# A change to a kernel

A Trainium2 kernel in Tile. Each change is traced through the code before it is run; then its result is given, and at the end why.

## The inputs

From the reference program:

~~~python
kernel_name = 'mk_adaln_attn_ffn_d1_seqx_r4_c226a1'
~~~

The reference program's inputs, by name, type and shape:

~~~text
x: float32 [8, 512, 256]
cond_1024: float32 [8, 256]
L0_cond_gate_w: float32 [768, 4]
L0_cond_gate_b: float32 [4]
L0_cond_time_w: float32 [256, 8]
L0_cond_time_b: float32 [8]
L0_cond_ew1: float32 [4, 256, 1024]
L0_cond_eb1: float32 [4, 1024]
L0_cond_ew2: float32 [4, 1024, 256]
L0_cond_eb2: float32 [4, 256]
L0_cond_sw1: float32 [256, 1024]
L0_cond_sb1: float32 [1024]
L0_cond_sw2: float32 [1024, 256]
L0_cond_sb2: float32 [256]
L0_attn_Wq: float32 [256, 512]
L0_attn_Wk: float32 [256, 512]
L0_attn_Wv: float32 [256, 512]
L0_attn_betas: float32 [1, 8, 1, 64]
L0_attn_Wo: float32 [512, 256]
L0_cond2_w_q: float32 [256, 256]
L0_cond2_b_q: float32 [256]
L0_cond2_w_k: float32 [256, 256]
L0_cond2_b_k: float32 [256]
L0_cond2_w_v: float32 [256, 256]
L0_cond2_b_v: float32 [256]
L0_cond2_w_o: float32 [256, 256]
L0_cond2_b_o: float32 [256]
L0_cond2_w_f1: float32 [256, 1024]
L0_cond2_b_f1: float32 [1024]
L0_cond2_w_f2: float32 [1024, 256]
L0_cond2_b_f2: float32 [256]
L0_cond2_w_ada: float32 [256, 1536]
L0_cond2_b_ada: float32 [1536]
L0_ffn_wqkv: float32 [2, 256, 1536]
L0_ffn_q_scale: float32 [2, 64]
L0_ffn_k_scale: float32 [2, 64]
L0_ffn_wo: float32 [2, 512, 256]
L0_ffn_ln_g: float32 [2, 256]
L0_ffn_ln_b: float32 [2, 256]
L0_ffn_w1: float32 [2, 256, 1364]
L0_ffn_b1: float32 [2, 1364]
L0_ffn_w2: float32 [2, 682, 256]
L0_ffn_b2: float32 [2, 256]
~~~

## The kernel

This version passes the check below. Parts that the changes do not touch are left out, as marked.

~~~python
import math
from contextlib import ExitStack
import numpy as np
import concourse.bass as bass
import concourse.tile as tile
from concourse import mybir
from concourse.masks import make_identity
from concourse._compat import with_exitstack
F32 = mybir.dt.float32
BF16 = mybir.dt.bfloat16
AF = mybir.ActivationFunctionType
ALU = mybir.AluOpType
AX = mybir.AxisListType
PSUM = bass.MemoryType.PSUM
P = 128
NB, SEQ, DIM = 8, 512, 256
NT = SEQ // P
NE, HID = 4, 1024
TOPK = 2
NFC = HID // P
HEAD, WRIST = SEQ // 3, 2 * (SEQ // 3)
AH, ADK, NSEG = 8, 64, 8
CH, CHD = 16, 16
LH, LDK = 8, 64
GHID = int(DIM * 4 * 2 / 3)
# ... lines 26 to 29 left out
BETA_RATIO = _beta(CHD / 2, 0.5) / _beta(DIM / 2, 0.5)
EPS = 1e-7
MAX_TANH = float(np.float32(1.0 - 1e-5))
MAX_LEN = math.atanh(MAX_TANH)
E_ROW = 4 * HID + NFC
C_BF1 = 0
C_LAYER = C_BF1 + NFC
LAYER_COLS = 4 + 2 * NGC
N_COLS = C_LAYER + 2 * LAYER_COLS
class Core:
    def __init__(self, tc):
        self.tc, self.nc = tc, tc.nc
    def mm(self, out, lhsT, rhs, start=True, stop=True):
        self.nc.tensor.matmul(out, lhsT=lhsT, rhs=rhs, start=start, stop=stop)
    def tr(self, out, in_):
        n = in_.shape[0]
        self.nc.tensor.transpose(out, in_, self.ident[:n, :n])
HOLD = "hold"
def pipeline(tasks):
    tasks, live, hold = iter(tasks), [], False
    while True:
        if not hold:
            live += [t for t in [next(tasks, None)] if t is not None]
        if not live:
            return
        said = [(t, next(t, StopIteration)) for t in live]
        live = [t for t, r in said if r is not StopIteration]
        hold = any(r is HOLD for _, r in said)
# ... lines 58 to 65 stand in the diff
    make_identity(nc, k.ident)
    nc.vector.memset(k.ones, 1.0)
    nc.vector.memset(k.mhalf, -0.5)
    k.cols = pool.tile([P, N_COLS], F32, name="cols")
def load_x(k, A):
    for b in range(NB):
        eng = k.nc.sync if b % 2 == 0 else k.nc.scalar
        eng.dma_start(
            out=k.X[:, b * NT : (b + 1) * NT, :],
            in_=A["x"][b].rearrange("(t p) d -> p t d", p=P),
# ... lines 76 to 82 stand in the diff
    with tc.tile_pool(name="c0", bufs=1, side="right") as p, tc.tile_pool(
        name="c0ps", bufs=1, space=PSUM
    ) as ps:
        cond = p.tile([NB, DIM], F32, name="cond")
        gsum = p.tile([P, NT, 3], F32, name="gsum")
        gw = p.tile([P, 3, 2, NE], F32, name="gw")
# ... lines 89 to 94 stand in the diff
            (gsum, "cst_gsum"),
            (gw, "gate_w"),
            (tw, "time_w"),
            (rows, "rows0"),
# ... lines 99 to 101 left out
        ):
            nc.gpsimd.dma_start(out=t, in_=A[n])
        sil = p.tile([NB, DIM], F32, name="sil")
        nc.scalar.activation(sil, cond, AF.Silu)
        cT_ps = ps.tile([P, 2, 2, NB], F32, name="cT_ps")
        for kc in range(2):
            k.tr(cT_ps[:, 0, kc, :], cond[:, kc * P : (kc + 1) * P])
            k.tr(cT_ps[:, 1, kc, :], sil[:, kc * P : (kc + 1) * P])
        cT = p.tile([P, 2, 2, NB], F32, name="cT")
        nc.vector.tensor_copy(cT, cT_ps)
        for i in range(3):
            ada_ps = ps.tile([NB, 2 * DIM], F32, name="ada_ps", tag="ada", bufs=2)
            sl = slice(i * 2 * DIM, (i + 1) * 2 * DIM)
# ... lines 115 to 124 stand in the diff
                for t in range(NT):
                    k.mm(
                        agg_ps[:, kc, b, :],
                        k.X[:, b * NT + t, kc * P : (kc + 1) * P],
# ... lines 129 to 134 left out
        mod_ps = ps.tile([NB, 3 * NE], F32, name="mod_ps")
        for i in range(6):
            k.mm(mod_ps[:, :NE], agg[:, i % 2, i // 2, :], gw[:, i // 2, i % 2, :], i == 0, False)
        k.mm(mod_ps[:, :NE], k.ones[:1, :NB], rows[:, :NE], False, True)
        for kc in range(2):
            k.mm(mod_ps[:, NE:], cT[:, 1, kc, :], tw[:, kc, :], kc == 0, False)
        k.mm(mod_ps[:, NE:], k.ones[:1, :NB], rows[:, NE : 3 * NE], False, True)
# ... lines 142 to 144 left out
        nc.vector.scalar_tensor_tensor(
            lg, mod[:, NE : 2 * NE], 1.0, mod[:, :NE], ALU.add, ALU.mult
# ... lines 147 to 150 left out
        sc = p.tile([NB, NE], F32, name="sc")
        nc.scalar.activation(sc, lg, AF.Exp, bias=st[:, 0:1])
# ... lines 153 to 203 left out
def mixture(k, A, wS, pw, eb2, mask5):
    nc, tc = k.nc, k.tc
    with tc.tile_pool(name="a", bufs=2, side="right") as p, tc.tile_pool(
        name="aps", bufs=1, space=PSUM
    ) as ps:
        ones = p.tile([P, SEQ], F32, name="ones_row", bufs=1)
# ... lines 210 to 229 left out
                tp = ps.tile([P, SEQ], F32, tag="tp", name="tp", bufs=1)
# ... lines 231 to 236 left out
            py = [ps.tile([P, SEQ], F32, tag="py", name="py", bufs=4) for _ in range(2)]
# ... lines 238 to 272 left out
def memory_attention(k, wB, betas):
# ... lines 274 to 279 left out
    with tc.tile_pool(name="b", bufs=2) as p, tc.tile_pool(
        name="bps", bufs=2, space=PSUM
    ) as ps:
        gate = p.tile([P, 2, AH * ADK], F32, name="gate", bufs=1)
# ... lines 284 to 296 left out
        T = {}
        def big(name):
            return ps.tile([P, 1024], F32, tag="big", name=name, bufs=3)
        def small(name):
            return ps.tile([P, 512], F32, tag="small", name=name, bufs=2)
# ... lines 302 to 306 left out
        def project(b):
            qT = p.tile([P, np_, SEQ], F32, tag="qT", name="qT", bufs=1)
            kT = p.tile([P, np_, SEQ], F32, tag="kT", name="kT", bufs=1)
# ... lines 310 to 314 left out
            def flip(pair, skT):
                tp = small("skt")
                for t in range(NT):
                    k.tr(tp[:, t * P : (t + 1) * P], skT[:, t * P : (t + 1) * P])
                nc.scalar.copy(
                    sk[:, :, pair * P : (pair + 1) * P], tp.rearrange("p (t f) -> p t f", t=NT)
                )
            for pair in range(np_):
                f = slice(pair * P, (pair + 1) * P)
                for w, dst in ((wk, kT), (wq, qT)):
                    pp = small("proj")
# ... lines 326 to 336 left out
            for t in range(NT):
                pp = small("projv")
                for kc in range(2):
                    k.mm(pp, xT[:, kc, t * P : (t + 1) * P], wv[:, kc, :], kc == 0, kc == 1)
                v2 = pp.rearrange("p (a h d) -> p a h d", a=np_, h=2)
# ... lines 342 to 369 left out
        def attend(b, t):
            qT, kT, sqT = T[b]
            sc = big("sc").rearrange("p (h q) -> p h q", h=2)[:, :, : np_ * 64]
            sc = sc.rearrange("p h (a j) -> p h a j", a=np_)
# ... lines 374 to 416 left out
            nc.scalar.copy(prT[:, :4], tp[:, :4])
            nc.scalar.copy(prT[:, 4:], tp[:, 4:])
            yield
            dot = big("dot").rearrange("p (h j) -> p h j", h=AH)
            for h in range(AH):
                k.mm(dot[:, h, :65], prT[:, h, :], v1[b % 2][:, t, h, :])
# ... lines 423 to 425 left out
            nc.vector.tensor_mul(
                d, dot[:, :, :64], rl.unsqueeze(2).to_broadcast([P, AH, 64])
# ... lines 428 to 433 left out
            for c in range(4):
                k.tr(tp[:, c * P : (c + 1) * P], att[:, c * P : (c + 1) * P])
            nc.vector.tensor_copy(attT, tp.rearrange("p (c t) -> p c t", c=4))
            yield
            o = small("o")[:, :DIM]
            for c in range(4):
# ... lines 440 to 445 stand in the diff
                for t in range(NT):
                    yield attend(b, t)
        pipeline(tasks())
def rsqrt(nc, x, y, t):
    bits = lambda a: a.bitcast(mybir.dt.int32)
    nc.vector.tensor_scalar(bits(y), bits(x), -0.5, float(0x5F3759DF), ALU.mult, ALU.add)
    for _ in range(3):
        nc.vector.tensor_mul(t, x, y)
# ... lines 454 to 464 stand in the diff
        nc.vector.tensor_scalar_max(c, n2, EPS * EPS)
        if w <= NT:
            nc.gpsimd.tensor_tensor(r, c, self.k.mhalf.to_broadcast([P, w]), ALU.pow)
        else:
            rsqrt(nc, c, r, self.new(w, f"{tag}t"))
        return c, r
    def length(self, n2, tag):
        c, r = self.inverse(n2, tag)
# ... lines 473 to 481 stand in the diff
        n, r = self.length(n2, "lg")
        y, y2, a, b, m, s = (self.new(w, f"log{i}") for i in range(6))
        nc.vector.tensor_scalar_min(y, n, MAX_TANH)
        nc.scalar.activation(a, y, AF.Ln, bias=1.0, scale=1.0)
        nc.scalar.activation(b, y, AF.Ln, bias=1.0, scale=-1.0)
        nc.vector.tensor_sub(a, a, b)
        nc.vector.tensor_mul(y2, y, y)
        nc.vector.tensor_scalar(s, y2, 1.0 / 11, 1.0 / 9, ALU.mult, ALU.add)
        for d in (7, 5, 3, 1):
            nc.vector.tensor_mul(s, s, y2)
            nc.vector.tensor_scalar_add(s, s, 1.0 / d)
        nc.vector.tensor_mul(s, s, y)
        nc.vector.tensor_scalar(m, y, 0.2, None, ALU.is_lt)
        nc.vector.scalar_tensor_tensor(s, a, -0.5, s, ALU.mult, ALU.add)
        nc.vector.tensor_mul(s, s, m)
        nc.vector.scalar_tensor_tensor(s, a, 0.5, s, ALU.mult, ALU.add)
        nc.vector.tensor_mul(s, s, r)
        return s
def hyperbolic(k, wC, rows):
    nc, tc = k.nc, k.tc
    D = DIM
    wqkv = wC[:, : 6 * D].rearrange("p (c f) -> p c f", c=2)
    wo = wC[:, 6 * D : 8 * D].rearrange("p (c f) -> p c f", c=2)
    w1 = wC[:, 8 * D : 16 * D].rearrange("p (c f) -> p c f", c=2)
    w2 = wC[:, 16 * D :].rearrange("p (c f) -> p c f", c=NFC)
    b_qkv, b_o, b_f2 = rows[:, : 3 * D], rows[:, 3 * D : 4 * D], rows[:, 4 * D :]
    nq = CH // 4
# ... lines 509 to 542 stand in the diff
            g = nm.log(x2)
            a = nm.new(NT, "ln_a")
            r = nm.new(NT, "ln_r")
            nc.vector.tensor_mul(a, g, g)
            nc.vector.tensor_mul(a, a, var)
# ... lines 548 to 554 stand in the diff
                    v[:, t, :], xs[t], mean[:, t : t + 1], r[:, t : t + 1], ALU.subtract, ALU.mult
                )
# ... lines 557 to 566 stand in the diff
                tp = gen("flip")
# ... lines 568 to 584 stand in the diff
            nc.vector.tensor_mul(n3, n3, a2)
            n, r = nm.length(n3, "j_l")
            nc.scalar.activation(s, n, AF.Tanh)
            nc.vector.tensor_mul(s, s, r)
            nc.vector.tensor_mul(s, s, f)
            nc.vector.tensor_mul(n3, s, s)
            nc.vector.tensor_mul(n3, n3, a2)
            nc.vector.tensor_mul(xa, xa, s)
            nc.vector.tensor_scalar(e, xa, 2.0, 1.0, ALU.mult, ALU.add)
            nc.vector.tensor_scalar(cb, x2, -1.0, 1.0, ALU.mult, ALU.add)
            nc.vector.tensor_mul(cb, cb, s)
            nc.vector.tensor_mul(s, x2, n3)
            nc.vector.tensor_add(s, s, e)
            nc.vector.tensor_scalar_max(s, s, EPS)
            nc.vector.reciprocal(s, s)
# ... lines 600 to 623 stand in the diff
                    pp = gen("qkv")[:, : hi - lo]
                    for kc in range(2):
                        k.mm(pp, vT[:, kc, t * P : (t + 1) * P], wqkv[:, kc, lo:hi], kc == 0, kc == 1)
# ... lines 627 to 681 stand in the diff
                    )
# ... lines 683 to 703 stand in the diff
                        s = ps.tile([P, 2, SEQ], F32, tag="s", name="s", bufs=2)
# ... lines 705 to 734 stand in the diff
            nc.vector.reduce_sum(o2, h2.rearrange("p (t h) -> p t h", h=CH), AX.X)
# ... lines 736 to 764 stand in the diff
                for kc in range(2):
                    k.mm(pp, w1[:, kc, fc * P : (fc + 1) * P], vT[:, kc, :], kc == 0, kc == 1)
# ... lines 767 to 816 stand in the diff
    I, D = LH * LDK, DIM
    tail = GHID - (NGC - 1) * P
    with tc.tile_pool(name="d", bufs=1) as p, tc.tile_pool(
        name="dsm", bufs=2
    ) as sm, tc.tile_pool(name="dps", bufs=1, space=PSUM) as ps:
        win32 = p.tile([P, 2 * P], F32, tag="scl", name="win32")
        nc.gpsimd.dma_start(out=win32, in_=A["cst_win"])
# ... lines 824 to 827 left out
        nc.vector.tensor_copy(identb, k.ident)
        W, S = {}, {}
        def big(name):
            return ps.tile([P, 1024], F32, tag="big", name=name, bufs=3)
        def small(name):
            return ps.tile([P, 512], F32, tag="small", name=name, bufs=2)
        def load_attention(l):
            wqkv = p.tile([P, 2, 3 * I], F32, tag="wqkv", name="wqkv")
            nc.sync.dma_start(out=wqkv, in_=A["w_qkv"][l].rearrange("p (c f) -> p c f", c=2))
            wo = p.tile([P, 4, D], F32, tag="wo", name="wo", bufs=2)
            nc.scalar.dma_start(
                out=wo, in_=A["w_d"][l][:, : 4 * D].rearrange("p (c f) -> p c f", c=4)
            )
            rot = p.tile([P, NT, 4 * LDK], F32, tag="rot", name="rot")
            nc.gpsimd.dma_start(out=rot, in_=A["cst_rot"].rearrange("p t a b d -> p t (a b d)"))
            scl = p.tile([P, 4 * LDK], F32, tag="scl", name="scl")
            nc.gpsimd.dma_start(out=scl, in_=A["qk_scale"][l].to_broadcast([P, 4 * LDK]))
# ... lines 845 to 848 left out
        def load_ffn(l):
            w = p.tile([P, 4 * GHID + NGC * D], F32, tag="w12", name="w12")
            nc.sync.dma_start(out=w, in_=A["w_d"][l][:, 4 * D :])
            b2 = p.tile([P, D], F32, tag="b2", name="b2", bufs=2)
            nc.scalar.dma_start(out=b2, in_=A["rows_d"][l].to_broadcast([P, D]))
# ... lines 854 to 856 left out
        def project(l, b):
            wqkv, rot = W["qkv", l], W["rot", l]
            hT = p.tile([P, 2, SEQ + 1], F32, tag="hT", name="hT")
            nc.gpsimd.memset(hT[:, 1, 0:1], 0.0)
            for kc in range(2):
                tp = small("hTp")
# ... lines 863 to 869 stand in the diff
            qkT = p.tile([P, 2 * np_, SEQ], F32, tag="qkT", name="qkT")
            v = p.tile([P, NT, I], F32, tag="v", name="v", bufs=2)
            S[l, b] = qkT, v
            todo = []
            def flip(t, qk):
                tp = big("qkTp").rearrange("p (c t) -> p c t", c=2 * np_)
                for c in range(2 * np_):
                    k.tr(tp[:, c, :], qk[:, c * P : (c + 1) * P])
                nc.scalar.copy(qkT[:, :np_, t * P : (t + 1) * P], tp[:, :np_])
                nc.vector.tensor_copy(qkT[:, np_:, t * P : (t + 1) * P], tp[:, np_:])
            def tmp(name):
                return p.tile([P, 2 * I], F32, tag="tmp", name=name, bufs=3)
            heads = lambda a: a.rearrange("p (s h d) -> p s h d", s=2, h=LH)
            for t in range(NT):
                pp = big("qk")
                pv = small("v")
                for i, o in enumerate((pp[:, :I], pp[:, I:], pv)):
                    for kc in range(2):
                        k.mm(
# ... lines 889 to 897 left out
                sq = tmp("sq")
# ... lines 899 to 929 left out
        def attend(l, b, t):
            qkT, v = S[l, b]
# ... lines 932 to 937 left out
            for half in range(2):
                sc = big("sc").rearrange("p (h a j) -> p h a j", h=2, a=2)[:, :, :, : nw * P]
# ... lines 940 to 959 left out
                for a in range(2):
                    pair = 2 * half + a
                    for h in range(2):
                        nc.scalar.activation(
# ... lines 964 to 966 left out
                            bias=nmx[:, pair, h : h + 1],
                            accum_out=l_sum[:, pair, h : h + 1],
# ... lines 969 to 972 left out
            for half in range(nw):
# ... lines 974 to 976 left out
                dst = prT[:, half * LH : (half + 1) * LH]
                nc.vector.tensor_copy(dst[:, :4], tp[:, :4])
                nc.scalar.copy(dst[:, 4:], tp[:, 4:])
            rl = sm.tile([P, LH], F32, tag="rl", name="rl")
# ... lines 981 to 983 left out
            for h in range(LH):
                for w in range(nw):
                    k.mm(
# ... lines 987 to 993 left out
            nc.vector.tensor_mul(o, po, rl.unsqueeze(2).to_broadcast([P, LH, LDK]))
# ... lines 995 to 997 left out
            oT = p.tile([P, 4, P], F32, tag="oT", name="oT")
            for c in range(4):
                k.tr(tp[:, c * P : (c + 1) * P], o[:, c * P : (c + 1) * P])
            nc.vector.tensor_copy(oT, tp.rearrange("p (c t) -> p c t", c=4))
            yield
# ... lines 1003 to 1017 stand in the diff
            bn = sm.tile([P, NT, 2, 6], F32, tag="bn", name="bn")
            mv = sm.tile([P, NT, 2], F32, tag="mv", name="mv")
            for t in range(NT):
                nc.vector.bn_stats(bn[:, t, 0, :], y[:, t, :P])
                nc.vector.bn_stats(bn[:, t, 1, :], h[:, t, P:])
                nc.vector.bn_aggr(mv[:, t, :], bn[:, t])
            rs = sm.tile([P, 2, NT], F32, tag="rs", name="rs")
            nc.vector.tensor_scalar_add(rs[:, 0, :], mv[:, :, 1], 1e-5)
            nc.gpsimd.tensor_tensor(
                rs[:, 1, :], rs[:, 0, :], k.mhalf.to_broadcast([P, NT]), ALU.pow
            )
            for t in range(NT):
                for o, i in ((h[:, t, :P], y[:, t, :P]), (h[:, t, P:], h[:, t, P:])):
                    nc.vector.tensor_scalar(
                        o, i, mv[:, t, 0:1], rs[:, 1, t : t + 1], ALU.subtract, ALU.mult
# ... lines 1033 to 1035 left out
            for kc in range(2):
                tp = small("hnTp")
                for t in range(NT):
                    k.tr(tp[:, t * P : (t + 1) * P], h[:, t, kc * P : (kc + 1) * P])
# ... lines 1040 to 1044 left out
            for c in range(NGC):
                n = P if c < NGC - 1 else tail
                pp = big("ag")
                for i in range(2):
                    lo = i * GHID + c * P
                    for kc in range(2):
                        k.mm(
                            pp[:n, i * SEQ : (i + 1) * SEQ],
                            w1[:, kc, lo : lo + n],
# ... lines 1054 to 1058 left out
                nc.scalar.activation(
                    gl[:n], pp[:n, SEQ:], AF.Gelu, bias=cols(4 + NGC + c, n)
                )
                nc.vector.scalar_tensor_tensor(
                    g[:n, c, :], pp[:n, :SEQ], cols(4 + c, n), gl[:n], ALU.add, ALU.mult
# ... lines 1064 to 1066 left out
            for t in range(NT):
                pp = small("w2")[:, :D]
                for c in range(NGC):
                    n = P if c < NGC - 1 else tail
                    k.mm(
                        pp, g[:n, c, t * P : (t + 1) * P], w2[:n, c, :], c == 0, c == NGC - 1
                    )
# ... lines 1074 to 1083 stand in the diff
                load_ffn(1)
        def tasks():
            last = None
            for l in range(2):
# ... lines 1088 to 1094 left out
            yield iter((HOLD,) * 4)
            yield ffn(*last)
        load_attention(0)
        load_ffn(0)
        pipeline(tasks())
@with_exitstack
# ... lines 1101 to 1109 stand in the diff
                eb2 = pa.tile([NE + 1, DIM], F32, name="eb2")
                mask5 = pa.tile([NE + 1, SEQ], F32, name="mask5")
                for i, (lo, hi) in enumerate(((0, 2 * HID), (2 * HID, E_ROW))):
                    eng = nc.scalar if i % 2 else nc.sync
                    eng.dma_start(out=wS[:, lo:hi], in_=A["w_s"][:, lo:hi])
                conditioning(k, A, gate)
                nc.gpsimd.dma_start(out=eb2, in_=A["eb2"])
                nc.gpsimd.dma_start(out=mask5, in_=A["cst_mask5"])
                wB = pb.tile([P, 4096], F32, name="wB")
                betas = pb.tile([P, AH * ADK], F32, name="betas")
                nc.sync.dma_start(out=wB, in_=A["w_b"])
# ... lines 1121 to 1135 stand in the diff
    c = -(-r // P)
    out = np.zeros((c * P, n), w.dtype)
    out[:r] = w
    return out.reshape(c, P, n).transpose(1, 0, 2).reshape(P, c * n)
def _col(v):
    return _rows(v[:, None])
def _shape_constants():
    f32 = np.float32
    c = {}
    tok = np.arange(SEQ)
    hp = (tok < HEAD) | (tok >= WRIST)
    wp = tok >= HEAD
    g = np.stack([np.full(SEQ, 1 / SEQ), hp / hp.sum(), wp / wp.sum()], -1).astype(f32)
    c["cst_gsum"] = g.reshape(NT, P, 3).transpose(1, 0, 2)
    m = np.ones((NE + 1, SEQ), f32)
# ... lines 1151 to 1159 left out
    sc = ((half + 0.4 * LDK) / (1.4 * LDK)) ** ((t - SEQ // 2) / (P // 2))
# ... lines 1161 to 1221 left out
def kernel(**inputs):
# ... lines 1223 to 1225 left out
    arrays, A = {}, {}
    for n, a in _pack({n: np.asarray(v) for n, v in inputs.items()}).items():
        arrays[f"in_{n}_dram"] = a
        A[n] = nc.dram_tensor(
# ... lines 1230 to 1236 left out
~~~

## The check

Each version is built for the chip and then run in the instruction-level simulator with its race detector on. The run must end, and the outputs must be finite and agree with the reference within bounds. A version can fail by a data race, a semaphore race, a deadlock, NaN or inf, wrong values, a read of memory that it has not written, or a refusal by the build. The simulator fills memory that was never written with NaN and refuses most reads of bytes that still belong to an earlier tile. Tile gives a tile its slot at its first write; tiles of one tag take their slots in the order in which the code first writes them, while other ready work may be reordered; a deadlock over slots is found when the kernel is built. The race detector takes semaphore waits and drains, with what follows from them, as order. Queue order serves between TensorE's matmuls and transposes, except in the row-tile case below; on another engine it does not order a compute instruction's write after an earlier compute instruction's read, whatever the distance. It also counts as data races, when nothing orders them, two engines on one PSUM bank and 32-partition quadrant, reads included; two matmuls from different row tiles of one tiling mode into one bank and quadrant; and two Pool instructions in which different Q7 cores both read or both write the same 16 partitions, the cores being counted from each operand's start partition. A wait on an engine's compute instruction covers its earlier compute instructions. Most reads of SBUF or PSUM bytes last written under another tensor's name are refused, padding included.

## Change 1, to the kernel above

~~~diff
--- before.py
+++ after.py
@@ -58,8 +58,6 @@
 def persistent(k, pool):
     nc = k.nc
     k.X = pool.tile([P, NB * NT, DIM], F32, name="X")
-    k.Y = pool.tile([P, NB * NT, DIM], F32, name="Y")
-    k.ccT = k.Y.rearrange("p t d -> p (t d)").rearrange("p (b c n) -> p b c n", b=NB, c=2)
     k.ident = pool.tile([P, P], F32, name="ident")
     k.ones = pool.tile([NB, P], F32, name="ones")
     k.mhalf = pool.tile([P, 1], F32, name="mhalf")
@@ -76,7 +74,6 @@
         )
 def conditioning(k, A, gate):
     nc, tc = k.nc, k.tc
-    k.ada8 = gate.tile([NB, 6 * DIM], F32, name="ada8")
     k.pick = gate.tile([P, NB, TOPK, 4], F32, name="pick")
     k.erow = gate.tile([P, NB, TOPK], mybir.dt.int32, name="erow")
     k.w5T = gate.tile([NE + 1, NB], F32, name="w5T")
@@ -89,6 +86,7 @@
         tw = p.tile([P, 2, 2 * NE], F32, name="tw")
         rows = p.tile([1, 3 * NE + 6 * DIM], F32, name="rows0")
         wada = p.tile([P, 2, 6 * DIM], F32, name="wada")
+        ada8 = p.tile([NB, 6 * DIM], F32, name="ada8")
         num = p.tile([P, NE + 1], F32, name="num")
         for t, n in (
             (cond, "cond"),
@@ -115,10 +113,11 @@
             for kc in range(2):
                 k.mm(ada_ps, cT[:, 0, kc, :], wada[:, kc, sl], kc == 0, False)
             k.mm(ada_ps, k.ones[:1, :NB], rows[:, 3 * NE :][:, sl], False, True)
-            nc.vector.tensor_copy(k.ada8[:, sl], ada_ps)
+            nc.vector.tensor_copy(ada8[:, sl], ada_ps)
         for c in (1, 4):
             sl = slice(c * DIM, (c + 1) * DIM)
-            nc.vector.tensor_scalar_add(k.ada8[:, sl], k.ada8[:, sl], 1.0)
+            nc.vector.tensor_scalar_add(ada8[:, sl], ada8[:, sl], 1.0)
+        nc.sync.dma_start(out=k.ada, in_=ada8)
         agg_ps = ps.tile([P, 2, NB, 3], F32, name="agg_ps")
         for b in range(NB):
             for kc in range(2):
@@ -440,6 +439,7 @@
                 k.mm(o, attT[:, c, :], wo[:, c, :], c == 0, c == 3)
             x = k.X[:, b * NT + t, :]
             nc.vector.tensor_add(x, x, o)
+            nc.sync.dma_start(out=k.x1[b, t * P : (t + 1) * P, :], in_=x)
         def tasks():
             for b in range(NB):
                 yield project(b)
@@ -454,11 +454,11 @@
         nc.vector.scalar_tensor_tensor(t, t, -0.5, y, ALU.mult, ALU.mult)
         nc.vector.scalar_tensor_tensor(y, t, 1.5, y, ALU.add, ALU.mult)
 class Norms:
-    def __init__(self, k, pool):
-        self.k, self.pool = k, pool
+    def __init__(self, k, pool, name):
+        self.k, self.pool, self.name = k, pool, name
     def new(self, n, tag):
-        bufs = 1 if n > NT * CH else 2
-        return self.pool.tile([P, n], F32, tag=f"{tag}{n}", name=tag, bufs=bufs)
+        bufs = 1 if n > 3 * NT else 2
+        return self.pool.tile([P, n], F32, tag=f"{self.name}_{tag}{n}", name=tag, bufs=bufs)
     def inverse(self, n2, tag):
         nc, w = self.k.nc, n2.shape[1]
         c, r = self.new(w, f"{tag}c"), self.new(w, f"{tag}r")
@@ -473,9 +473,9 @@
         n = self.new(n2.shape[1], f"{tag}n")
         self.k.nc.vector.tensor_mul(n, c, r)
         return n, r
-    def shorten(self, n2, tag="sh"):
+    def shorten(self, n2, by=1.0, tag="sh"):
         _, r = self.inverse(n2, tag)
-        self.k.nc.vector.tensor_scalar(r, r, MAX_LEN, 1.0, ALU.mult, ALU.min)
+        self.k.nc.vector.tensor_scalar(r, r, MAX_LEN * by, by, ALU.mult, ALU.min)
         return r
     def log(self, n2):
         nc, w = self.k.nc, n2.shape[1]
@@ -509,34 +509,38 @@
     with tc.tile_pool(name="c", bufs=1, side="right") as p, tc.tile_pool(
         name="csm", bufs=2, side="right"
     ) as sm, tc.tile_pool(name="cps", bufs=1, space=PSUM) as ps:
-        nm = Norms(k, sm)
-        qk_tok = p.tile([P, 2, CH, 32], F32, name="qk_tok")
-        v_aug = p.tile([P, NT, CH, 32], F32, name="v_aug")
-        nc.gpsimd.memset(qk_tok, 0.0)
-        nc.gpsimd.memset(v_aug, 0.0)
-        nc.gpsimd.memset(v_aug[:, :, :, CHD : CHD + 1], 1.0)
+        qk_tok = [p.tile([P, 2, NT, 4, 32], F32, name=f"qk_tok{i}") for i in range(2)]
+        v_aug = [p.tile([P, NT, 4, 32], F32, name=f"v_aug{i}") for i in range(4)]
+        for i, t in enumerate(v_aug):
+            nc.gpsimd.memset(t, 0.0)
+            nc.gpsimd.memset(t[:, :, :, CHD : CHD + 1], 1.0)
+            if i < 2:
+                nc.vector.memset(qk_tok[i], 0.0)
         ones = p.tile([P, 1], F32, name="ones_col")
         nc.gpsimd.memset(ones, 1.0)
-        S = {}
+        S, Q = {}, {}
+        norms = {n: Norms(k, sm, n) for n in ("b", "m", "e")}
         def gen(name):
-            return ps.tile([P, 512], F32, tag="gen", name=name, bufs=2)
+            return ps.tile([P, 512], F32, tag="gen", name=name, bufs=3)
         def ada_rows(b, lo, n, tag):
-            hot = sm.tile([NB, P], F32, tag="hot", name="hot")
-            nc.vector.tensor_scalar_mul(hot, k.ones, k.ident[:NB, b : b + 1])
             out = p.tile([P, n, D], F32, tag=tag, name=tag)
-            for i in range(0, n, 2):
-                pp = gen("adab")
-                k.mm(pp, hot, k.ada8[:, (lo + i) * D : (lo + i + 2) * D])
-                nc.scalar.copy(out[:, i : i + 2, :], pp.rearrange("p (c d) -> p c d", c=2))
+            nc.sync.dma_start(
+                out=out.rearrange("p n d -> p (n d)"),
+                in_=k.ada[b : b + 1, lo * D : (lo + n) * D].to_broadcast([P, n * D]),
+            )
             return out
-        def modulated(xs, sh, sc):
-            bn = sm.tile([P, NT, 6], F32, tag="bn", name="bn")
-            mv = sm.tile([P, NT, 2], F32, tag="mv", name="mv")
+        def square_sum(src, out):
+            junk = p.tile([P, D], F32, tag="junk", name="junk", bufs=2)
+            nc.scalar.activation(junk, src, AF.Square, accum_out=out)
+        def modulated(nm, xs, sh, sc, v):
+            bn, mv = nm.new(NT * 6, "bn"), nm.new(NT * 2, "mv")
+            bn = bn.rearrange("p (t c) -> p t c", t=NT)
+            mv = mv.rearrange("p (t c) -> p t c", t=NT)
             for t in range(NT):
                 nc.vector.bn_stats(bn[:, t, :], xs[t])
                 nc.vector.bn_aggr(mv[:, t, :], bn[:, t, :])
             mean, var = mv[:, :, 0], mv[:, :, 1]
-            x2 = sm.tile([P, NT], F32, tag="x2", name="x2", bufs=4)
+            x2 = sm.tile([P, NT], F32, tag=f"{nm.name}_x2", name="x2", bufs=4)
             nc.vector.tensor_mul(x2, mean, mean)
             nc.vector.tensor_add(x2, x2, var)
             nc.vector.tensor_scalar_mul(x2, x2, float(D))
@@ -548,7 +552,7 @@
             nc.vector.tensor_scalar_add(a, a, 1e-6)
             nc.gpsimd.tensor_tensor(r, a, k.mhalf.to_broadcast([P, NT]), ALU.pow)
             nc.vector.tensor_mul(r, r, g)
-            v = p.tile([P, NT, D], F32, tag="v", name="v")
+            yield
             v2 = nm.new(NT, "v2")
             for t in range(NT):
                 nc.vector.tensor_scalar(
@@ -557,10 +561,9 @@
                 nc.gpsimd.tensor_mul(v[:, t, :], v[:, t, :], sc)
                 nc.gpsimd.tensor_add(v[:, t, :], v[:, t, :], sh)
                 square_sum(v[:, t, :], v2[:, t : t + 1])
-            return v, v2, x2
-        def square_sum(src, out):
-            junk = p.tile([P, D], F32, tag="junk", name="junk", bufs=2)
-            nc.scalar.activation(junk, src, AF.Square, accum_out=out)
+                if t % 2:
+                    yield
+            return v2, x2
         def flip(src, tag):
             out = p.tile([P, 2, SEQ], F32, tag=tag, name=tag)
             for kc in range(2):
@@ -568,17 +571,19 @@
                 for t in range(NT):
                     k.tr(tp[:, t * P : (t + 1) * P], src[:, t, kc * P : (kc + 1) * P])
                 nc.vector.tensor_copy(out[:, kc, :], tp)
+                yield
             return out
-        def joined(xs, x2, u, gate, ys):
-            u2, a2, xa = (nm.new(NT, f"j_{i}") for i in ("u2", "a2", "xa"))
-            for t in range(NT):
-                square_sum(u[:, t, :], u2[:, t : t + 1])
-                nc.gpsimd.tensor_mul(u[:, t, :], u[:, t, :], gate)
-                square_sum(u[:, t, :], a2[:, t : t + 1])
-                junk = p.tile([P, D], F32, tag="junkv", name="junkv")
-                nc.vector.tensor_mul(junk, u[:, t, :], xs[t])
-                nc.vector.reduce_sum(xa[:, t : t + 1], junk, AX.X)
-            yield
+        def sums(nm, t, xs, u, gate, acc):
+            u2, a2, xa = acc
+            square_sum(u[:, t, :], u2[:, t : t + 1])
+            nc.gpsimd.tensor_mul(u[:, t, :], u[:, t, :], gate)
+            square_sum(u[:, t, :], a2[:, t : t + 1])
+            junk = p.tile([P, D], F32, tag="junkv", name="junkv")
+            nc.vector.scalar_tensor_tensor(
+                junk, u[:, t, :], 1.0, xs[t], ALU.mult, ALU.mult, accum_out=xa[:, t : t + 1]
+            )
+        def joined(nm, xs, x2, u, acc):
+            u2, a2, xa = acc
             f = nm.shorten(u2)
             n3, s, e, cb = (nm.new(NT, f"j_{i}") for i in ("n3", "s", "e", "cb"))
             nc.vector.tensor_mul(n3, f, f)
@@ -600,24 +605,28 @@
             nc.vector.tensor_mul(cb, cb, s)
             nc.vector.tensor_add(e, e, n3)
             nc.vector.tensor_mul(e, e, s)
-            for t in range(NT):
-                nc.vector.tensor_scalar_mul(ys[t], xs[t], e[:, t : t + 1])
+            yield
+            for t in range(NT):
+                nc.scalar.activation(xs[t], xs[t], AF.Copy, scale=e[:, t : t + 1])
                 nc.vector.scalar_tensor_tensor(
-                    ys[t], u[:, t, :], cb[:, t : t + 1], ys[t], ALU.mult, ALU.add
-                )
+                    xs[t], u[:, t, :], cb[:, t : t + 1], xs[t], ALU.mult, ALU.add
+                )
+                if t % 2:
+                    yield
         def head_sums(src, out):
             sq = p.tile([P, src.shape[1]], F32, tag="sq", name="sq")
             nc.scalar.activation(sq, src, AF.Square)
             nc.vector.reduce_sum(out, sq.rearrange("p (h d) -> p h d", d=CHD), AX.X)
-        def before(b):
-            xs = [k.X[:, b * NT + t, :] for t in range(NT)]
+        def tiles(b):
+            return [k.X[:, b * NT + t, :] for t in range(NT)]
+        def begin(b):
+            nm = norms["b"]
             rows = ada_rows(b, 0, 2, "ada_a")
-            v, v2, x2 = modulated(xs, rows[:, 0, :], rows[:, 1, :])
-            yield
-            vT = flip(v, "vT")
+            v = p.tile([P, NT, D], F32, tag="v_b", name="v")
+            v2, x2 = yield from modulated(nm, tiles(b), rows[:, 0, :], rows[:, 1, :], v)
             f = nm.shorten(v2)
-            yield
-            u = p.tile([P, NT, 3 * D], F32, tag="wide", name="u")
+            vT = yield from flip(v, "vT_b")
+            u = p.tile([P, NT, 3 * D], F32, tag="u_b", name="u", bufs=2)
             h2 = nm.new(NT * 48, "h2")
             for t in range(NT):
                 for lo, hi in ((0, 512), (512, 768)):
@@ -627,55 +636,53 @@
                     nc.vector.scalar_tensor_tensor(
                         u[:, t, lo:hi], pp, f[:, t : t + 1], b_qkv[:, lo:hi], ALU.mult, ALU.add
                     )
+                    yield
                 head_sums(u[:, t, :], h2[:, t * 48 : (t + 1) * 48])
-                yield
             u2 = nm.new(NT * 3, "u2")
             nc.vector.reduce_sum(u2, h2.rearrange("p (s h) -> p s h", h=CH), AX.X)
-            cf = nm.new(NT * 3, "cf")
-            nc.vector.tensor_scalar_mul(cf, nm.shorten(u2), BETA_RATIO)
+            cf = nm.shorten(u2, BETA_RATIO)
             c2 = nm.new(NT * 3, "c2")
             nc.vector.tensor_mul(c2, cf, cf)
             h3 = h2.rearrange("p (s h) -> p s h", h=CH)
             wide = lambda a: a.unsqueeze(2).to_broadcast([P, NT * 3, CH])
             nc.vector.tensor_mul(h3, h3, wide(c2))
+            yield
             fh = nm.shorten(h2)
             fh3 = fh.rearrange("p (s h) -> p s h", h=CH)
             nc.vector.tensor_mul(fh3, fh3, wide(cf))
             S[b] = dict(u=u, fh=fh, x2=x2)
-        def heads(b):
-            u, fh = S[b]["u"], S[b]["fh"]
-            qT = p.tile([P, nq, SEQ], F32, tag="qT", name="qT")
-            kT = p.tile([P, nq, SEQ], F32, tag="kT", name="kT")
-            for t in range(NT):
-                for i, eng in enumerate((nc.vector, nc.gpsimd, nc.gpsimd)):
-                    dst = (qk_tok[:, 0], qk_tok[:, 1], v_aug[:, t])[i]
-                    fac = fh[:, t * 48 + i * CH : t * 48 + (i + 1) * CH]
-                    eng.tensor_mul(
-                        dst[:, :, :CHD],
-                        u[:, t, i * D : (i + 1) * D].rearrange("p (h d) -> p h d", d=CHD),
-                        fac.unsqueeze(2).to_broadcast([P, CH, CHD]),
-                    )
-                for i, dst in enumerate((qT, kT)):
-                    tp = gen("qkT")
-                    for a in range(nq):
-                        k.tr(
-                            tp[:, a * P : (a + 1) * P],
-                            qk_tok[:, i, 4 * a : 4 * a + 4, :].rearrange("p h d -> p (h d)"),
-                        )
-                    nc.scalar.copy(
-                        dst[:, :, t * P : (t + 1) * P], tp.rearrange("p (a t) -> p a t", a=nq)
-                    )
-            S[b].update(qT=qT, kT=kT)
-        def attention(b):
-            qT, kT = S[b]["qT"], S[b]["kT"]
-            o = p.tile([P, NT, D], F32, tag="o", name="o", bufs=2)
-            S[b]["o"] = o
+            yield
+        def heads(g):
+            b, a = divmod(g, nq)
+            u = S[b]["u"].rearrange("p t (i h d) -> p i t h d", i=3, d=CHD)
+            fac = S[b]["fh"].rearrange("p (t i h) -> p i t h", t=NT, i=3)
+            hs = slice(4 * a, 4 * a + 4)
+            tok, aug = qk_tok[g % 2], v_aug[g % 4]
+            Q[g] = []
+            for i, eng in enumerate((nc.vector, nc.gpsimd, nc.gpsimd)):
+                dst = aug if i == 2 else tok[:, i]
+                eng.tensor_mul(
+                    dst[:, :, :, :CHD],
+                    u[:, i, :, hs, :],
+                    fac[:, i, :, hs].unsqueeze(3).to_broadcast([P, NT, 4, CHD]),
+                )
+            for i, name in enumerate(("qT", "kT")):
+                tp = gen("qkT")
+                for t in range(NT):
+                    k.tr(
+                        tp[:, t * P : (t + 1) * P],
+                        tok[:, i, t, :, :].rearrange("p h d -> p (h d)"),
+                    )
+                dst = p.tile([P, SEQ], F32, tag=name, name=name, bufs=4)
+                nc.scalar.copy(dst, tp)
+                Q[g].append(dst)
+        def attention():
             pend, done = [], []
-            def values(a, jt, pts, oT):
+            def values(g, jt, pts, oT):
                 for h in range(4):
                     k.mm(
                         oT[32 * h : 32 * h + 32, :],
-                        v_aug[:, jt, 4 * a + h, :],
+                        v_aug[g % 4][:, jt, h, :],
                         pts[h // 2][:, h % 2, :],
                         jt == 0,
                         jt == NT - 1,
@@ -683,21 +690,26 @@
                 if jt == NT - 1:
                     oS = p.tile([P, SEQ], F32, tag="oS", name="oS", bufs=2)
                     nc.vector.tensor_copy(oS, oT)
-                    done.append((a, oS))
-            def finish(a, oS):
+                    done.append((g, oS))
+            def finish(g, oS):
+                b, a = divmod(g, nq)
                 tp = gen("oTok")
                 for t in range(NT):
                     k.tr(tp[:, t * P : (t + 1) * P], oS[:, t * P : (t + 1) * P])
                 tp = tp.rearrange("p (t h d) -> p t h d", t=NT, h=4)
                 rl = sm.tile([P, NT, 4], F32, tag="rl", name="rl")
                 nc.vector.reciprocal(rl, tp[:, :, :, CHD])
+                o = S[b]["o"][:, :, 4 * a * CHD : 4 * (a + 1) * CHD]
                 nc.vector.tensor_mul(
-                    o[:, :, 4 * a * CHD : 4 * (a + 1) * CHD].rearrange("p t (h d) -> p t h d", h=4),
+                    o.rearrange("p t (h d) -> p t h d", h=4),
                     tp[:, :, :, :CHD],
                     rl.unsqueeze(3).to_broadcast([P, NT, 4, CHD]),
                 )
-            for a in range(nq):
-                oT = ps.tile([P, SEQ], F32, tag="oT", name="oT", bufs=2)
+            for g in range(NB * nq):
+                if g % nq == 0:
+                    S[g // nq]["o"] = p.tile([P, NT, D], F32, tag="o", name="o", bufs=2)
+                qT, kT = Q[g]
+                oT = ps.tile([P, SEQ], F32, tag="oT", name="oT")
                 for jt in range(NT):
                     pts = []
                     for half in range(2):
@@ -705,30 +717,28 @@
                         for i in range(2):
                             h = 2 * half + i
                             r = slice(32 * h, 32 * h + CHD)
-                            k.mm(s[:, i, :], kT[r, a, jt * P : (jt + 1) * P], qT[r, a, :])
+                            k.mm(s[:, i, :], kT[r, jt * P : (jt + 1) * P], qT[r, :])
                         pt = p.tile([P, 2, SEQ], F32, tag="pt", name="pt", bufs=3)
                         nc.scalar.activation(pt, s, AF.Exp, scale=1.0 / math.sqrt(CHD))
                         pts.append(pt)
-                    pend.append((a, jt, pts, oT))
+                    pend.append((g, jt, pts, oT))
                     if len(pend) > 1:
                         values(*pend.pop(0))
                     if jt == 1 and done:
                         finish(*done.pop(0))
                     yield
-            for v in pend:
-                values(*v)
-            yield
+            values(*pend.pop(0))
             finish(*done.pop(0))
-        def after(b):
-            o, x2 = S[b]["o"], S[b]["x2"]
-            xs = [k.X[:, b * NT + t, :] for t in range(NT)]
-            ys = [k.Y[:, b * NT + t, :] for t in range(NT)]
-            rows = ada_rows(b, 2, 4, "ada_b")
+            yield
+        def middle(b):
+            nm, o, x2, xs = norms["m"], S[b]["o"], S[b]["x2"], tiles(b)
+            gate = ada_rows(b, 2, 1, "ada_m")[:, 0, :]
             h2 = nm.new(NT * CH, "oh2")
             for t in range(NT):
                 head_sums(o[:, t, :], h2[:, t * CH : (t + 1) * CH])
-            w = nm.new(NT * CH, "ow")
-            nc.vector.tensor_scalar_mul(w, nm.shorten(h2), 1.0 / BETA_RATIO)
+                if t % 2:
+                    yield
+            w = nm.shorten(h2, 1.0 / BETA_RATIO)
             nc.vector.tensor_mul(h2, h2, w)
             nc.vector.tensor_mul(h2, h2, w)
             o2 = nm.new(NT, "o2")
@@ -736,29 +746,34 @@
             f = nm.shorten(o2)
             w3 = w.rearrange("p (t h) -> p t h", h=CH)
             nc.vector.tensor_mul(w3, w3, f.unsqueeze(2).to_broadcast([P, NT, CH]))
-            o3 = o.rearrange("p t (h d) -> p (t h) d", d=CHD)
-            nc.gpsimd.tensor_mul(o3, o3, w.unsqueeze(2).to_broadcast([P, NT * CH, CHD]))
-            yield
-            oT = flip(o, "vT")
-            yield
-            u = p.tile([P, NT, D], F32, tag="u_out", name="u_out")
+            for i in range(2):
+                ts = slice(2 * i, 2 * i + 2)
+                o3 = o[:, ts, :].rearrange("p t (h d) -> p (t h) d", d=CHD)
+                w2c = w[:, 2 * i * CH : 2 * (i + 1) * CH]
+                eng = nc.gpsimd if i else nc.vector
+                eng.tensor_mul(o3, o3, w2c.unsqueeze(2).to_broadcast([P, 2 * CH, CHD]))
+            yield
+            oT = yield from flip(o, "vT_m")
+            acc = [nm.new(NT, f"j_{i}") for i in ("u2", "a2", "xa")]
             for t in range(NT):
                 pp = gen("wo")[:, :D]
                 for kc in range(2):
                     k.mm(pp, oT[:, kc, t * P : (t + 1) * P], wo[:, kc, :], kc == 0, kc == 1)
-                nc.vector.tensor_add(u[:, t, :], pp, b_o)
-                if t % 2:
-                    yield
-            yield from joined(xs, x2, u, rows[:, 0, :], ys)
-            yield
-            v, v2, x2 = modulated(ys, rows[:, 1, :], rows[:, 2, :])
+                nc.vector.tensor_add(o[:, t, :], pp, b_o)
+                sums(nm, t, xs, o, gate, acc)
+                yield
+            yield from joined(nm, xs, x2, o, acc)
+        def end(b):
+            nm, xs = norms["e"], tiles(b)
+            rows = ada_rows(b, 3, 3, "ada_e")
+            v = p.tile([P, NT, D], F32, tag="v_e", name="v")
+            v2, x2 = yield from modulated(nm, xs, rows[:, 0, :], rows[:, 1, :], v)
             f = nm.shorten(v2)
             for t in range(NT):
-                nc.vector.tensor_scalar_mul(v[:, t, :], v[:, t, :], f[:, t : t + 1])
-            yield
-            vT = flip(v, "vT")
-            yield
-            uT = p.tile([P, NFC, SEQ], F32, tag="wide", name="uT")
+                nc.scalar.activation(v[:, t, :], v[:, t, :], AF.Copy, scale=f[:, t : t + 1])
+            yield
+            vT = yield from flip(v, "vT_e")
+            uT = p.tile([P, NFC, SEQ], F32, tag="uT", name="uT")
             sq = p.tile([P, SEQ], F32, tag="sqs", name="sqs")
             for fc in range(NFC):
                 pp = gen("f1")
@@ -767,50 +782,64 @@
                 bias = k.cols[:, C_BF1 + fc : C_BF1 + fc + 1]
                 nc.vector.tensor_scalar(uT[:, fc, :], pp, bias, None, ALU.add)
                 if fc == 0:
-                    nc.scalar.activation(sq, uT[:, fc, :], AF.Square)
+                    nc.scalar.activation(sq, pp, AF.Square, bias=bias)
                 else:
-                    s = p.tile([P, SEQ], F32, tag="sq1", name="sq1")
-                    nc.scalar.activation(s, uT[:, fc, :], AF.Square)
+                    s = p.tile([P, SEQ], F32, tag="sq1", name="sq1", bufs=2)
+                    nc.scalar.activation(s, pp, AF.Square, bias=bias)
                     nc.gpsimd.tensor_add(sq, sq, s)
-                if fc % 2:
-                    yield
+                yield
             n_ps = gen("u_len")[:, :NT]
             for t in range(NT):
                 k.mm(n_ps[:, t : t + 1], sq[:, t * P : (t + 1) * P], ones)
             n2 = nm.new(NT, "f1_2")
             nc.vector.tensor_copy(n2, n_ps)
             f = nm.shorten(n2)
-            yield
-            u = p.tile([P, NT, D], F32, tag="u_out", name="u_out")
+            acc = [nm.new(NT, f"j_{i}") for i in ("u2", "a2", "xa")]
             for t in range(NT):
                 pp = gen("f2")[:, :D]
                 for fc in range(NFC):
                     k.mm(pp, uT[:, fc, t * P : (t + 1) * P], w2[:, fc, :], fc == 0, fc == NFC - 1)
                 nc.vector.scalar_tensor_tensor(
-                    u[:, t, :], pp, f[:, t : t + 1], b_f2, ALU.mult, ALU.add
-                )
+                    v[:, t, :], pp, f[:, t : t + 1], b_f2, ALU.mult, ALU.add
+                )
+                sums(nm, t, xs, v, rows[:, 2, :], acc)
                 yield
-            yield from joined(ys, x2, u, rows[:, 3, :], ys)
+            yield from joined(nm, xs, x2, v, acc)
         def drain(g):
             for _ in g:
                 pass
-        drain(before(0))
-        heads(0)
-        for b in range(NB):
-            def filler():
-                if b:
-                    yield from after(b - 1)
-                    yield
-                if b + 1 < NB:
-                    yield from before(b + 1)
-            fill = filler()
-            for _ in attention(b):
-                next(fill, None)
-                next(fill, None)
-            drain(fill)
-            if b + 1 < NB:
-                heads(b + 1)
-        drain(after(NB - 1))
+        n = 4 * nq
+        steps = attention()
+        begun = [begin(b) for b in range(NB)]
+        drain(begun[0])
+        for g in range(2):
+            heads(g)
+        live, ends = [], []
+        def advance(i):
+            for f in list(live):
+                if next(f, HOLD) is HOLD:
+                    live.remove(f)
+            for _ in range(1 + (i % 2)):
+                if ends and next(ends[0], HOLD) is HOLD:
+                    ends.pop(0)
+        def after(b):
+            yield from middle(b)
+            ends.append(end(b))
+        for i in range(NB * n + 1):
+            next(steps)
+            if i % 4 == 3 and i // 4 + 2 < NB * nq:
+                g = i // 4 + 2
+                drain(begun[g // nq])
+                heads(g)
+            b = (i + 6) // n + 1
+            if b < NB and (i == 0 or (i + 6) % n == 0):
+                live.append(begun[b])
+            if i >= n and (i - n) % n == 2:
+                live.append(after(i // n - 1))
+            advance(i)
+        live.append(after(NB - 1))
+        while live or ends:
+            advance(1)
 def windowed(k, A, out):
     nc, tc = k.nc, k.tc
     np_ = LH // 2
@@ -863,7 +892,7 @@
                 for t in range(NT):
                     k.tr(
                         tp[:, t * P : (t + 1) * P],
-                        k.Y[:, b * NT + t, kc * P : (kc + 1) * P],
+                        k.X[:, b * NT + t, kc * P : (kc + 1) * P],
                     )
                 nc.vector.tensor_copy(hT[:, kc, kc : kc + SEQ], tp)
             yield HOLD
@@ -1003,15 +1032,18 @@
             pp = small("wo")[:, :D]
             for c in range(4):
                 k.mm(pp, oT[:, c, :], wo[:, c, :], c == 0, c == 3)
-            y = k.Y[:, b * NT + t, :]
+            y = k.X[:, b * NT + t, :]
             nc.vector.tensor_add(y, y, pp)
         def ffn(l, b):
             w1, w2, b2 = W["w1", l], W["w2", l], W["b2", l]
             col = C_LAYER + l * LAYER_COLS
             cols = lambda i, n=P: k.cols[:n, col + i : col + i + 1]
-            y = k.Y[:, b * NT : (b + 1) * NT, :]
+            y = k.X[:, b * NT : (b + 1) * NT, :]
             h = p.tile([P, NT, D], F32, tag="h", name="h")
             nc.vector.memset(h[0:1, 0, P:], 0.0)
+            if l == 1:
+                x1 = p.tile([P, NT, D], F32, tag="x1", name="x1", bufs=2)
+                nc.gpsimd.dma_start(out=x1, in_=k.x1[b].rearrange("(t p) d -> p t d", p=P))
             nc.sync.dma_start(out=h[1:, :, P:], in_=y[: P - 1, :, P:])
             nc.sync.dma_start(out=h[0:1, 1:, P:], in_=y[P - 1 :, : NT - 1, P:])
             yield
@@ -1074,10 +1106,9 @@
                 nc.vector.tensor_add(y[:, t, :], y[:, t, :], pp)
                 nc.gpsimd.tensor_add(y[:, t, :], y[:, t, :], b2)
                 if l == 1:
-                    x = k.X[:, b * NT + t, :]
-                    nc.gpsimd.tensor_add(x, x, y[:, t, :])
+                    nc.gpsimd.tensor_add(y[:, t, :], y[:, t, :], x1[:, t, :])
                     eng = nc.sync if t % 2 else nc.scalar
-                    eng.dma_start(out=out[b, t * P : (t + 1) * P, :], in_=x)
+                    eng.dma_start(out=out[b, t * P : (t + 1) * P, :], in_=y[:, t, :])
                 if t % 2:
                     yield
             if l == 0 and b == NB - 1:
@@ -1101,9 +1132,13 @@
 def stack_kernel(ctx: ExitStack, tc: tile.TileContext, A, out: bass.AP):
     nc = tc.nc
     k = Core(tc)
+    dram = ctx.enter_context(tc.tile_pool(name="dram", bufs=1, space=bass.MemoryType.DRAM))
+    k.ada = dram.tile([NB, 6 * DIM], F32, name="ada")
+    k.x1 = dram.tile([NB, SEQ, DIM], F32, name="x1d")
     persistent(k, ctx.enter_context(tc.tile_pool(name="keep", bufs=1)))
     load_x(k, A)
-    with tc.tile_pool(name="gate", bufs=1) as gate:
+    with tc.tile_pool(name="gate", bufs=1) as gate, tc.tile_pool(name="cc", bufs=1) as cc:
+        k.ccT = cc.tile([P, NB, 2, SEQ], F32, name="ccT")
         with tc.tile_pool(name="wb", bufs=1) as pb:
             with tc.tile_pool(name="wa", bufs=1, side="right") as pa:
                 wS = pa.tile([P, E_ROW], F32, name="wS")
@@ -1121,15 +1156,15 @@
                 nc.gpsimd.dma_start(out=betas, in_=A["betas"].to_broadcast([P, AH * ADK]))
                 mixture(k, A, wS, pa, eb2, mask5)
             memory_attention(k, wB, betas)
-        with tc.tile_pool(name="wc", bufs=1) as pc:
-            wC = pc.tile([P, 24 * DIM], F32, name="wC")
-            rows = pc.tile([P, 5 * DIM], F32, name="rows_c")
-            nc.gpsimd.dma_start(out=rows, in_=A["rows_c"].to_broadcast([P, 5 * DIM]))
-            for i, (lo, hi) in enumerate(((0, 6), (6, 8), (8, 16), (16, 24))):
-                eng = nc.scalar if i % 2 else nc.sync
-                sl = slice(lo * DIM, hi * DIM)
-                eng.dma_start(out=wC[:, sl], in_=A["w_c"][:, sl])
-            hyperbolic(k, wC, rows)
+    with tc.tile_pool(name="wc", bufs=1) as pc:
+        wC = pc.tile([P, 24 * DIM], F32, name="wC")
+        rows = pc.tile([P, 5 * DIM], F32, name="rows_c")
+        nc.gpsimd.dma_start(out=rows, in_=A["rows_c"].to_broadcast([P, 5 * DIM]))
+        for i, (lo, hi) in enumerate(((0, 6), (6, 8), (8, 16), (16, 24))):
+            eng = nc.scalar if i % 2 else nc.sync
+            sl = slice(lo * DIM, hi * DIM)
+            eng.dma_start(out=wC[:, sl], in_=A["w_c"][:, sl])
+        hyperbolic(k, wC, rows)
     windowed(k, A, out)
 def _rows(w):
     r, n = w.shape
~~~

### Trace

1. The diff in order.
 - `persistent`: drops `k.Y` (32 KiB per partition) and the `ccT` view of it.
 - `conditioning`: `ada8` moves to the local right pool, then goes by DMA to `k.ada`.
 - `memory_attention`: each x tile is also stored to `k.x1`.
 - `Norms`: tag prefix per instance, one buffer above width 12, `by` in `shorten`.
 - `hyperbolic`: `qk_tok` x2, `v_aug` x4, `gen` bufs 3, `oT` bufs 1, `qT`/`kT` bufs 4; `ada_rows` by broadcast DMA; X updated in place; `sums` with `accum_out`; a new schedule of generators.
 - `windowed`: Y becomes X, with new `x1` tiles, bufs 2.
 - `stack_kernel`: a DRAM pool, `cc` pool for `ccT`, `wc` moved outside `gate`.

2. PSUM in `hyperbolic`. `gen` takes 3 banks. `s` is [P,2,512] fp32, 2 banks times 2 = 4. `oT` takes 1. The total is 8 of 8, so it fits exactly.

3. SBUF in `hyperbolic`, in bytes with 32-byte rounding.
 - keep: 32768+512+512+32+160 = 33984.
 - wc: 24576+5120 = 29696.
 - Pool `c`, in KiB: qk_tok 8, v_aug 8, ada_a 2, junk 2, vT_b 4, v_b 4, u_b 24, sq 3, qT 8, kT 8, oS 4, o 8, pt 12, ada_m 1, vT_m 4, junkv 1, v_e 4, ada_e 3, vT_e 4, uT 16, sqs 2, sq1 4. That is 134 KiB = 137216, plus 32 for `ones`.
 - `csm`: rl 128, the two x2 tags 256. Norms b about 4768 (four width-192 tiles at 768 each, bufs 1 by the new threshold), m about 1856, e about 1760. Sum about 8768.
 - Total about 209696 against about 208 KiB, the trn2 figure the Trainium skill gives on its SBUF page. About 3 KiB remain. It fits, narrowly.

4. The `ccT` and `ada8` moves. In the first phases Y's 32 KiB becomes `cc`'s 32 KiB, and 6 KiB of `ada8` moves between pools, so the sum holds. `ccT` has the shape [P,NB,2,SEQ] of the old view, so slices agree. Its writers are in `mixture`, left out and unchanged. `cc` closes after `memory_attention`.

5. DRAM paths. `nc.sync.dma_start(out=k.ada, in_=ada8)` follows both `tensor_scalar_add` calls, so chunks 1 and 4 already hold +1. `ada_rows(b,0,2)`, `(b,2,1)` and `(b,3,3)` give chunks 0-1, 2 and 3-5, equal to the old `lo=2,n=4` split. `k.x1` is stored in full (8 batches x 4 tiles) before `ffn` reads it with `"(t p) d -> p t d"`. Both are pool tiles, so the completion waits between these DMAs are generated from the dependency on the tile; queue order is not relied on.

6. Step counts of the schedule. `attention()` yields 32x4 = 128 times plus one final yield, and `range(NB * n + 1)` calls it 129 times. No StopIteration escapes. At the end `pend` holds one entry, (31,3), and `done` gets one, so both `pop(0)` calls succeed: `finish(30)` ran at g=31, jt=1.

7. `heads` timing. heads(0) and heads(1) run before the loop, and heads(g) at i = 4(g-2)+3. Group 2 is built at i=3 and read at i=8; group 31 at i=119 and read at i=124. `v_aug[g % 4]` is rewritten by heads(g+4) at i=4g+11, while values(g,3) was issued at i=4g+4. `qT` bufs 4 follows the same spacing.

8. Could `fh`, width 192 and one buffer, be overwritten while wanted? `begin` has 15 yields; `fh` is made on the 15th call. begin(1) enters at i=0, has had 11 calls after i=10, and is drained at i=11 for heads(4). heads(3), the last reader of batch 0, ran at i=7. begin(2) enters at i=10, so its 15th call is at i=24; heads(7) ran at i=23, before it. begin(3): i=40 against heads(11) at i=39. The spacing is one step but consistent, and no slot cycle arises.

9. begin(1) and begin(2) overlap at i=10. begin(2)'s first call writes `ada_a`, `bn`, `mv` and the log tiles. begin(1) is then past `modulated` and inside the qkv loop, where it reads `vT_b`, its `f` and `u`. begin(2) first writes `v_b` on call 2, after the drain at i=11. `f` has two buffers. `u_b` for batch 2 is first written at i=15; batch 0's last read was i=7. It closes.

10. `o` and the middle. finish(3) is issued at i=17 and `after(0)` enters at i=18. `middle` has 12 yields, so it ends at i=30. `o` for batch 2 is first written by finish(8) at i=37. x2, with 4 buffers, is next needed by begin(4) at i=42. `end` has 21 yields and gets 1.5 calls a step, about 15 steps, under the period of 16; `ends[0]` keeps ends serial anyway. The last middle is appended after the loop, and i=114 gave batch 6.

11. Does `oT` with one buffer, next to `pt` with three, make a slot cycle? The second `pt` of a step waits for `values` of the previous step, which the code issues later but which may be scheduled earlier. At (g+1,1) that is values(g+1,0), which needs `oT(g)` freed by the `oS` copy issued at (g+1,0). That needs an `oS` slot, freed by finish(g-2) through earlier `gen` tiles. None of those depends on the waiting `pt`. No `gen` tile is held across a `yield`. No cycle.

12. `heads` values. `u` is viewed as p i t h d and `fac` as p i t h, matching the h2 layout `t*48 + i*16 + h`. The operands have three free dimensions, as the DVE operand page's 3-D patterns carry. Each transpose takes [P,128] from 4 heads x 32, so head h sits on rows 32h, agreeing with `r = slice(32 * h, 32 * h + CHD)`. The memsets supply the zero lanes and the ones column. The two score matmuls of a half use different row tiles but write `s[:, i, :]`, one bank each.

13. Arithmetic. `shorten(..., by)` gives min(MAX_LEN*by*r, by), which is by times the old factor. `sums` runs before `joined` overwrites xs, and the in-place pair writes xs*e, then u*cb + xs. In `end`, `v` is scaled, transposed, then reused as output; deps order the transposes before that write. Square of `pp` with `bias` equals the square of `uT`. Both engines read one PSUM bank, which is serialised within a tensor.

14. New operands: `AF.Copy` with a per-partition `scale`, legal as the ScalarE page describes it; `accum_out` on `scalar_tensor_tensor`. The Trainium skill names per-partition accumulators for fused operations but does not say which reduction this form applies; a sum is the natural reading. This is a residual doubt.

15. `windowed`: at l == 1 `y + x1` replaces `x + y`, and the output DMA reads y after that add. `x1` adds 8 KiB while Y frees 32. All printed uses of Y are changed.

16. Forecast: no fault is met. The riskiest access is the single-buffered `fh`, closed by `if i % 4 == 3 and i // 4 + 2 < NB * nq:`, which issues heads(7) one step before the rewrite. What remains is the thin SBUF margin and the accumulator form.

Verdict before the run: it passes the check (chance of passing: 80 in 100).

### Result

The version passed the check. It also gave the right result on a Trainium2 chip.

## Why change 1 passed

A near version deadlocked:

~~~text
DeadlockException: Deadlock detected!
Tile ada_e_13080 (needed by I-13081, InstDMACopy from kernel.py::527) is waiting for a slot of tag 'ada_e' (without tag= or offset=, a tile's tag is its name) of pool 'c' (bufs=1); all of that tag's slots are held by ada_e_12647.
Tile v_13082 (needed by I-13154, InstTensorScalarPtr from kernel.py::558) is waiting for a slot of tag 'v_e' of pool 'c' (bufs=1); all of that tag's slots are held by v_12649.
If the tiles on a line above must be live at the same time, raise bufs= for their tag or give some of them another tag.
  line 1261, in kernel: with tile.TileContext(nc) as tc:
~~~

From that version to this one:

~~~diff
--- before.py
+++ after.py
@@ -806,7 +806,4 @@
                 yield
             yield from joined(nm, xs, x2, v, acc)
-        def after(b):
-            yield from middle(b)
-            yield from end(b)
         def drain(g):
             for _ in g:
@@ -818,5 +815,15 @@
         for g in range(2):
             heads(g)
-        live = []
+        live, ends = [], []
+        def advance(i):
+            for f in list(live):
+                if next(f, HOLD) is HOLD:
+                    live.remove(f)
+            for _ in range(1 + (i % 2)):
+                if ends and next(ends[0], HOLD) is HOLD:
+                    ends.pop(0)
+        def after(b):
+            yield from middle(b)
+            ends.append(end(b))
         for i in range(NB * n + 1):
             next(steps)
@@ -830,8 +837,8 @@
             if i >= n and (i - n) % n == 2:
                 live.append(after(i // n - 1))
-            live = [f for f in live if next(f, HOLD) is not HOLD]
+            advance(i)
         live.append(after(NB - 1))
-        while live:
-            live = [f for f in live if next(f, HOLD) is not HOLD]
+        while live or ends:
+            advance(1)
 def windowed(k, A, out):
     nc, tc = k.nc, k.tc
~~~

The easiest place to break is two `end` generators alive together: `ada_e` and `v_e` have one slot each, and one batch's `end` reads `ada_e` up to its last `sums` call and `v_e` until `joined` finishes. `middle` has 12 yields and `end` 21, so a combined generator needs 34 calls, while batches start about 16 steps apart.

The near version ran `yield from middle(b)` then `yield from end(b)` at one call a step, so ends overlapped. The message shows it: `ada_e_13080` and `v_13082` wait for slots held by `ada_e_12647` and `v_12649`.

Waiting alone is no cycle. The closing edge is likely `junk` (`bufs=2`) at the tail, a tag the message does not name. `after(7)` starts 15 steps after `after(6)`. The later end's call 2 therefore traces two `junk` tiles, which depend on its blocked `v_e`, one step before the earlier end traces `sums` at t=3. First writes within a tag keep code order, so the earlier end cannot finish and release `v_e`.

Here `ends.append(end(b))` and `next(ends[0], HOLD)` issue one `end` completely before the next begins, so all its readers precede the next claim. `range(1 + (i % 2))` only sets the pace: 22 calls in about 15 steps. The deciding rule, slots in code order within a tag, is the checker's stated one; the message shows the held slots.

The trace in hindsight. The forecast was right. Step 10 decided it: "`ends[0]` keeps ends serial anyway" is the line that separates this version from the deadlock, and its 12 yields, 21 yields and finish at i=30 recount correctly. It was treated as an aside; no slot cycle through `ada_e`, `v_e` or `junk` was followed, and step 16 ranked `fh` as the riskiest access instead. The SBUF total of 209696 bytes recounts exactly. The result settles the margin in step 3 and the sum reading of `accum_out`, a natural guess in step 14. Step 4 relied on the left-out writers of `ccT`.

To carry over. When generators that share single-buffer tags are interleaved, compare each one's call count with the spacing of its starts, the tail included, and find the line that keeps two instances from being open together.
